# A change to a kernel

A Trainium2 kernel in Tile for eight cores. Each change is traced through the code before it is run; then its result is given, and at the end why.

## The inputs

From the reference program:

~~~python
kernel_name = 'mk_cond_resid_d2_seqx_r4_eb20ec'
~~~

The reference program's inputs, by name, type and shape, before any split over the cores:

~~~text
x: bfloat16 [2, 1024, 256]
cond_1024: bfloat16 [2, 256]
L0_cond_gate_w: bfloat16 [768, 4]
L0_cond_gate_b: bfloat16 [4]
L0_cond_time_w: bfloat16 [256, 8]
L0_cond_time_b: bfloat16 [8]
L0_cond_ew1: bfloat16 [4, 256, 1024]
L0_cond_eb1: bfloat16 [4, 1024]
L0_cond_ew2: bfloat16 [4, 1024, 256]
L0_cond_eb2: bfloat16 [4, 256]
L0_cond_sw1: bfloat16 [256, 1024]
L0_cond_sb1: bfloat16 [1024]
L0_cond_sw2: bfloat16 [1024, 256]
L0_cond_sb2: bfloat16 [256]
L1_cond_W_z: bfloat16 [256, 256]
L1_cond_U_z: bfloat16 [256, 256]
L1_cond_C_z: bfloat16 [256, 256]
L1_cond_b_z: bfloat16 [256]
L1_cond_W_r: bfloat16 [256, 256]
L1_cond_U_r: bfloat16 [256, 256]
L1_cond_C_r: bfloat16 [256, 256]
L1_cond_b_r: bfloat16 [256]
L1_cond_W: bfloat16 [256, 256]
L1_cond_U: bfloat16 [256, 256]
L1_cond_C: bfloat16 [256, 256]
L1_cond_b: bfloat16 [256]
~~~

## The kernel

This version passes the check below.

~~~python
import concourse.bass as bass
import concourse.tile as tile
from concourse import mybir
from concourse.libnrt import PhysicalAddress, get_dma_mask_from_physical, logical_to_physical_core_id
from concourse.masks import make_identity
BF = mybir.dt.bfloat16
F32 = mybir.dt.float32
U32 = mybir.dt.uint32
ALU = mybir.AluOpType
ACT = mybir.ActivationFunctionType
AX = mybir.AxisListType
ET = mybir.EngineType
T = 256
L = 1024
LH = L // 3
H = T // 2
K_ITERS = 9
TOL = 2.0 ** -6
def input_shard_spec():
    return {"x": ("core_a", None, None), "cond_1024": ("core_a", None)}
def kernel(tc: tile.TileContext, ins: dict, outs: list) -> None:
    nc = tc.nc
    groups = [list(range(8))]
    with (
        tc.sbuf_pool(name="const", bufs=1) as const,
        tc.sbuf_pool(name="wts", bufs=1) as wts,
        tc.sbuf_pool(name="work", bufs=4) as work,
        tc.sbuf_pool(name="keep", bufs=1) as keep,
        tc.sbuf_pool(name="st", bufs=2) as st,
    ):
        hbs = [keep.tile([128, 2, T + 2], BF, name=f"hb{i}") for i in range(K_ITERS)]
        bas = [keep.tile([128, 2, H + 1], BF, name=f"ba{i}") for i in range(K_ITERS)]
        flags = keep.tile([8, 1], F32, name="flags")
        xall = keep.tile([128, 8, 2 * T], BF, name="xall")
        vall = keep.tile([128, 8, 6], F32, name="vall")
        every = [keep.tile([128, 4, 256], BF, name=f"every{i}") for i in range(4)]
        with tc.collective(
            replica_groups=groups, sems=K_ITERS + 6,
            shared_outs=[t[:] for t in bas + every + [flags, xall, vall]],
        ) as cc:
            _body(tc, nc, ins, outs, const, wts, work, keep, st, hbs, bas, every, flags, xall, vall, cc)
def _phys(arm, rank):
    return logical_to_physical_core_id(arm.logical - arm.logical % 8 + rank, arm.node_id_4, trn_type="TRN2")
def _address(arm, rank):
    return PhysicalAddress.from_phys(_phys(arm, rank), node_id=arm.node_id_4)
def _engines(arm, src, dst):
    return get_dma_mask_from_physical(_phys(arm, src), _phys(arm, dst))
def _body(tc, nc, ins, outs, const, wts, work, keep, st, hbs, bas, every, flags, xall, vall, cc):
    with tc.psum_pool(name="psg", bufs=1) as psg:
        with tc.manual_schedule(engines={ET.PE, ET.Activation, ET.DVE, ET.Pool, ET.SP}):
            redo, env = _main(tc, nc, ins, outs, const, wts, work, keep, st, psg, hbs, bas, every, flags, cc)
        with tc.If(nc.values_load(redo[0:1, 0:1], min_val=0, max_val=1024) > 0):
            _sequential(nc, tc, outs, keep, st, xall=xall, vall=vall, cc=cc, **env)
def _main(tc, nc, ins, outs, const, wts, work, keep, st, psg, hbs, bas, every, flags, cc):
    wz = const.tile([128, 512], BF, name="wz")
    nc.vector.memset(wz[:], 0.0)
    pid = nc.vector.partition_id()
    chunk = pid % 4
    def ps(i, shape, name, dtype=F32):
        return psg.tile(shape, dtype, name=name, tag=f"b{i}")
    x = ins["x"]
    xa = keep.tile([128, 8, 256], BF, name="xa")
    xr = x[0, :, :].rearrange("(n p) d -> p n d", p=128)
    condb = keep.tile([128, 2], BF, name="condb")
    gw = keep.tile([128, 6, 4], BF, name="gw")
    tw = keep.tile([128, 2, 8], BF, name="tw")
    gtb = keep.tile([1, 12], BF, name="gtb")
    rows2 = [keep.tile([8, 128], BF, name=f"rows2{n}") for n in range(2)]
    ebr = keep.tile([40, 128], BF, name="ebr")
    w1s = [wts.tile([128, 2, 1024], BF, name=f"w1s{e}") for e in range(3)]
    w2s = [wts.tile([128, 8, 256], BF, name=f"w2s{e}") for e in range(3)]
    gwt = {n: wts.tile([128, 2, 256], BF, name=n) for n in
           ["L1_cond_" + a + b for a in "WUC" for b in ("_z", "_r", "")]}
    def load_gate(n):
        nc.sync.dma_start(out=gwt[n][:], in_=ins[n][:, :].rearrange("(k p) d -> p k d", p=128))
    for i in range(2):
        nc.sync.dma_start(out=xa[:, 4 * i : 4 * i + 4], in_=xr[:, 4 * i : 4 * i + 4])
    nc.scalar.dma_start(out=condb[:], in_=ins["cond_1024"][0, :].rearrange("(n p) -> p n", p=128))
    nc.scalar.dma_start(out=gw[:], in_=ins["L0_cond_gate_w"][:, :].rearrange("(n p) e -> p n e", p=128))
    nc.sync.dma_start(out=tw[:], in_=ins["L0_cond_time_w"][:, :].rearrange("(n p) e -> p n e", p=128))
    nc.scalar.dma_start(out=rows2[0][:], in_=ins["L0_cond_sb1"][:].rearrange("(n p) -> n p", p=128))
    nc.gpsimd.dma_start(out=gtb[:, 4:12], in_=ins["L0_cond_time_b"][:].unsqueeze(0))
    nc.gpsimd.dma_start(out=gtb[:, 0:4], in_=ins["L0_cond_gate_b"][:].unsqueeze(0))
    sw1 = ins["L0_cond_sw1"][:, :].rearrange("(k p) h -> p k h", p=128)
    for i in range(2):
        nc.sync.dma_start(out=w1s[0][:, :, i * 512 : (i + 1) * 512], in_=sw1[:, :, i * 512 : (i + 1) * 512])
    nc.sync.dma_start(out=w2s[0][:], in_=ins["L0_cond_sw2"][:, :].rearrange("(k p) d -> p k d", p=128))
    for n in ("C_z", "C", "C_r"):
        load_gate("L1_cond_" + n)
    warm = const.tile([1, 8], F32, name="warm")
    nc.vector.memset(warm[:], 0.0)
    nc.scalar.activation(warm[:], warm[:], ACT.Gelu_apprx_tanh)
    ident = const.tile([128, 128], BF, name="ident")
    make_identity(nc, ident[:])
    ind = const.tile([128, 8, 3], BF, name="ind")
    nc.gpsimd.memset(ind[:], 1.0)
    for t in range(8):
        lo, hi = t * 128, t * 128 + 128
        if lo < LH < hi:
            nc.gpsimd.affine_select(out=ind[:, t, 1:2], in_=ind[:, t, 1:2], compare_op=ALU.is_ge, fill=0.0,
                                    base=LH - lo - 1, pattern=[[0, 1]], channel_multiplier=-1)
        elif LH <= lo and hi <= 2 * LH:
            nc.gpsimd.memset(ind[:, t, 1:2], 0.0)
        elif LH <= lo < 2 * LH:
            nc.gpsimd.affine_select(out=ind[:, t, 1:2], in_=ind[:, t, 1:2], compare_op=ALU.is_ge, fill=0.0,
                                    base=lo - 2 * LH, pattern=[[0, 1]], channel_multiplier=1)
        if hi <= LH:
            nc.gpsimd.memset(ind[:, t, 2:3], 0.0)
        elif lo < LH:
            nc.gpsimd.affine_select(out=ind[:, t, 2:3], in_=ind[:, t, 2:3], compare_op=ALU.is_ge, fill=0.0,
                                    base=lo - LH, pattern=[[0, 1]], channel_multiplier=1)
    g4 = const.tile([40, 3], F32, name="g4")
    nc.gpsimd.memset(g4[:], 1.0)
    for lo, hi, k in ((0, 32, 8), (32, 40, 2)):
        nc.gpsimd.affine_select(out=g4[lo:hi, :], in_=g4[lo:hi, :], compare_op=ALU.is_ge, fill=0.0, base=-k,
                                pattern=[[-k, 3]], channel_multiplier=1)
    nc.gpsimd.dma_start(out=ebr[0:32, :], in_=ins["L0_cond_eb1"][:, :].rearrange("e (n p) -> (e n) p", p=128))
    nc.gpsimd.dma_start(out=ebr[32:40, :], in_=ins["L0_cond_eb2"][:, :].rearrange("e (n p) -> (e n) p", p=128))
    for i, n in enumerate(("L1_cond_b_z", "L1_cond_b_r", "L1_cond_b", "L0_cond_sb2")):
        nc.gpsimd.dma_start(out=rows2[1][2 * i : 2 * i + 2, :], in_=ins[n][:].rearrange("(n p) -> n p", p=128))
    regf = const.tile([128, 2, L], BF, name="regf")
    nc.vector.memset(regf[:], 0.0)
    nc.vector.memset(regf[:, 0, 0:LH], 1.0)
    nc.vector.memset(regf[:, 1, LH:2 * LH], 1.0)
    onef = const.tile([1, 128], F32, name="onef")
    nc.vector.memset(onef[:], 1.0)
    onec = const.tile([128, 1], F32, name="onec")
    nc.vector.memset(onec[:], 1.0)
    ones = const.tile([1, T], BF, name="ones")
    nc.vector.memset(ones[:], 1.0)
    lg8 = keep.tile([1, 8], F32, name="lg8")
    nc.vector.memset(lg8[:, 4:8], -3.0e38)
    one = const.tile([1, 1], BF, name="one")
    nc.vector.memset(one[:], 1.0)
    xo = keep.tile([128, 2, 256], BF, name="xo")
    nc.vector.tensor_copy(xo[:], xa[:, bass.ds(chunk * 2, 2), :])
    def keep_warm(n, cols=512, i=2):
        d = ps(i, [128, 512], "dummy")
        for _ in range(n):
            nc.tensor.matmul(d[:, 0:cols], wz[:, 0:128], wz[:, 0:cols], start=True, stop=True)
    keep_warm(7)
    pg = ps(1, [128, 512], "pg")
    for t in range(8):
        if t == 4:
            keep_warm(1, 128)
        for d in range(2):
            nc.tensor.matmul(pg[:, d * 3 : d * 3 + 3], xa[:, t, d * 128 : (d + 1) * 128], ind[:, t, :],
                             start=(t == 0 and d == 0), stop=(t == 7), skip_group_check=True)
    keep_warm(1, 64)
    pt = ps(3, [128, 1024], "pt", BF)
    for d in range(2):
        for n in range(2):
            nc.tensor.transpose(pt[:, d * 256 + n * 128 : d * 256 + (n + 1) * 128], xo[:, n, d * 128 : (d + 1) * 128], ident[:])
    th = keep.tile([128, 2], F32, name="th")
    nc.scalar.activation(th[:], condb[:], ACT.Tanh, scale=0.5)
    gwf = keep.tile([128, 6, 4], F32, name="gwf")
    nc.scalar.activation(gwf[:, 0:2], gw[:, 0:2], ACT.Copy, scale=1.0 / L)
    nc.scalar.activation(gwf[:, 2:6], gw[:, 2:6], ACT.Copy, scale=1.0 / (L - LH))
    twf = keep.tile([128, 2, 8], F32, name="twf")
    nc.scalar.activation(twf[:], tw[:], ACT.Copy)
    xT = keep.tile([128, 2, T], BF, name="xT")
    for d in range(2):
        nc.scalar.activation(xT[:, d, :], pt[:, d * 256 : (d + 1) * 256], ACT.Copy)
    nc.vector.tensor_scalar(th[:], th[:], 0.5, 0.5, ALU.mult, ALU.add)
    sl = keep.tile([128, 2], F32, name="sl")
    nc.vector.tensor_mul(sl[:], th[:], condb[:])
    sums = keep.tile([128, 6], F32, name="sums")
    nc.vector.tensor_copy(sums[:], pg[:, 0:6])
    pl = ps(0, [128, 512], "pl")
    nc.tensor.matmul(pl[0:1, 0:8], one[:], gtb[:, 4:12], start=True, stop=False)
    for d in range(2):
        nc.tensor.matmul(pl[0:1, 0:8], sl[:, d : d + 1], twf[:, d, :], start=False, stop=(d == 1))
    pl2 = ps(1, [128, 512], "pl2")
    nc.tensor.matmul(pl2[0:1, 0:4], one[:], gtb[:, 0:4], start=True, stop=False)
    for i in range(6):
        d, j = i // 3, i % 3
        nc.tensor.matmul(pl2[0:1, 0:4], sums[:, i : i + 1], gwf[:, j * 2 + d, :], start=False, stop=(i == 5))
    lg = keep.tile([1, 12], F32, name="lg")
    nc.vector.tensor_copy(lg[:, 4:12], pl[0:1, 0:8])
    nc.vector.scalar_tensor_tensor(lg[:, 0:4], lg[:, 4:8], 1.0, pl2[0:1, 0:4], ALU.add, ALU.mult)
    nc.vector.tensor_add(lg8[:, 0:4], lg[:, 0:4], lg[:, 8:12])
    mx = keep.tile([1, 8], F32, name="mx")
    mi = keep.tile([1, 8], U32, name="mi")
    nc.vector.max(mx[:], lg8[:])
    nc.vector.max_index(mi[:], mx[:], lg8[:])
    evs = []
    for j in range(2):
        evs.append(nc.values_load(mi[0:1, j : j + 1], engines=[ET.SP], min_val=0, max_val=3,
                                  skip_runtime_bounds_check_because="the index of a maximum over four experts"))
        w1 = ins["L0_cond_ew1"][bass.ds(evs[j], 1), :, :].rearrange("o (k p) h -> p (o k) h", p=128)
        for q in range(2 - j):
            h = slice(0, 1024) if j else slice(q * 512, q * 512 + 512)
            nc.sync.dma_start(out=w1s[1 + j][:, :, h], in_=w1[:, :, h])
    for j in range(2):
        w2 = ins["L0_cond_ew2"][bass.ds(evs[j], 1), :, :].rearrange("o (k p) d -> p (o k) d", p=128)
        for q in range(1 + j):
            k = slice(q * 4, q * 4 + 4) if j else slice(0, 8)
            nc.sync.dma_start(out=w2s[1 + j][:, k, :], in_=w2[:, k, :])
    for n in ("W_z", "W", "W_r", "U_r", "U_z", "U"):
        load_gate("L1_cond_" + n)
    reg = const.tile([128, 2, T], BF, name="reg")
    nc.vector.tensor_copy(reg[:], regf[:, :, bass.ds(chunk * T, T)])
    cols = keep.tile([128, 16], F32, name="cols")
    yps = [ps(6 + d, [128, T], f"y{d}") for d in range(2)]
    hss = {}
    ecol = keep.tile([128, 2, 10], F32, name="ecol")
    def up(e, q):
        ph = ps(2 + (e * 4 + q) % 4, [128, 2, T], "ph")
        hs = work.tile([128, 2, T], BF, name="hs", bufs=8)
        for i in range(2):
            ht = q * 2 + i
            for k in range(2):
                nc.tensor.matmul(ph[:, i, :], w1s[e][:, k, ht * 128 : (ht + 1) * 128], xT[:, k, :],
                                 start=(k == 0), stop=(k == 1))
        if e == 0 and q == 0:
            ptc = ps(0, [128, 1024], "ptc", BF)
            nc.tensor.transpose(ptc[:, 0:8], rows2[0][:], ident[0:8, 0:8])
            nc.scalar.activation(cols[:, 0:8], ptc[:, 0:8], ACT.Copy)
        for i in range(2):
            ht = q * 2 + i
            bias = cols[:, ht : ht + 1] if e == 0 else ecol[:, e - 1, ht : ht + 1]
            nc.scalar.activation(hs[:, i, :], ph[:, i, :], ACT.Gelu_apprx_tanh, bias=bias)
        if e == 1 and q == 0:
            token_weights()
        if e > 0:
            hw = work.tile([128, 2, T], BF, name="hw", bufs=8)
            nc.vector.tensor_tensor(hw[:], hs[:], wrow[:, e - 1 : e, :].to_broadcast([128, 2, T]), ALU.mult)
            hs = hw
        hss[e, q] = hs
    def down(e, q):
        for i in range(2):
            ht = q * 2 + i
            for d in range(2):
                nc.tensor.matmul(yps[d][:], w2s[e][:, ht, d * 128 : (d + 1) * 128], hss[e, q][:, i, :],
                                 start=(e == 0 and ht == 0), stop=(e == 2 and ht == 7), skip_group_check=True)
    wrow = keep.tile([128, 2, T], BF, name="wrow")
    def token_weights():
        pw = ps(0, [128, 512], "pw")
        nc.tensor.matmul(pw[:, 0:6], onef[:], wv[:].rearrange("o a b -> o (a b)"), start=True, stop=True)
        ws = keep.tile([128, 3, 2], F32, name="ws")
        nc.vector.tensor_copy(ws[:].rearrange("p a b -> p (a b)"), pw[:, 0:6])
        for j in range(2):
            nc.vector.tensor_scalar(wrow[:, j], reg[:, 0], ws[:, 1, j : j + 1], ws[:, 0, j : j + 1], ALU.mult, ALU.add)
        for j in range(2):
            nc.vector.scalar_tensor_tensor(wrow[:, j], reg[:, 1], ws[:, 2, j : j + 1], wrow[:, j], ALU.mult, ALU.add)
    up(0, 0)
    e4 = keep.tile([1, 4], F32, name="e4")
    nc.vector.tensor_scalar(e4[:], mx[:, 0:4], mx[:, 0:1], None, ALU.subtract)
    nc.scalar.activation(e4[:], e4[:], ACT.Tanh, scale=0.5)
    up(0, 1)
    mif = keep.tile([1, 2], BF, name="mif")
    nc.vector.tensor_copy(mif[:], mi[:, 0:2])
    eid = const.tile([40, 1], F32, name="eid")
    nc.vector.reduce_sum(eid[:], g4[:], axis=AX.X)
    hot = const.tile([40, 10], F32, name="hot")
    nc.vector.memset(hot[:], 0.0)
    for lo, hi, a, b in ((0, 32, 0, 8), (32, 40, 8, 10)):
        nc.vector.tensor_reduce(hot[lo:hi, a:b], ident[lo:hi, lo:hi].rearrange("p (e n) -> p n e", e=4), AX.X, ALU.add)
    up(0, 2)
    pi = ps(1, [128, 512], "pi")
    nc.tensor.matmul(pi[:, 0:2], ones[:, 0:128], mif[:], start=True, stop=True)
    eq = keep.tile([40, 2], F32, name="eq")
    nc.vector.tensor_scalar(eq[:], pi[0:40, 0:2], eid[:, 0:1], None, ALU.is_equal)
    pe = ps(1, [128, 512], "pe")
    den = keep.tile([1, 4], F32, name="den")
    nc.vector.tensor_scalar(den[:], e4[:], -1.0, 1.0, ALU.mult, ALU.add)
    se = keep.tile([40, 2, 10], BF, name="se")
    for j in range(2):
        nc.vector.tensor_scalar(se[:, j, :], hot[:], eq[:, j : j + 1], None, ALU.mult)
    nc.vector.reciprocal(den[:], den[:])
    wv = keep.tile([1, 3, 2], F32, name="wv")
    for h, e in ((1, 2.0), (2, 1.0)):
        nc.vector.tensor_scalar(wv[:, h, :], mif[:], e, -1.0, ALU.is_equal, ALU.mult)
    nc.vector.scalar_tensor_tensor(e4[:], e4[:], 1.0, den[:], ALU.add, ALU.mult)
    ssum = keep.tile([1, 2], F32, name="ssum")
    nc.vector.reduce_sum(ssum[:, 0:1], e4[:], axis=AX.X)
    nc.vector.reciprocal(ssum[:, 0:1], ssum[:, 0:1])
    nc.vector.tensor_scalar(e4[:], e4[:], ssum[:, 0:1], None, ALU.mult)
    nc.vector.tensor_scalar(ssum[:, 1:2], e4[:, 0:1], e4[:, 1:2], 1e-8, ALU.add, ALU.add)
    nc.vector.reciprocal(ssum[:, 1:2], ssum[:, 1:2])
    nc.vector.tensor_scalar(wv[:, 0, :], e4[:, 0:2], ssum[:, 1:2], None, ALU.mult)
    for h in (1, 2):
        nc.vector.tensor_mul(wv[:, h, :], wv[:, h, :], wv[:, 0, :])
    up(0, 3)
    down(0, 0)
    down(0, 1)
    nc.tensor.matmul(pe[:, 0:20], ebr[:], se[:].rearrange("p a b -> p (a b)"), start=True, stop=True)
    nc.scalar.activation(ecol[:].rearrange("p a b -> p (a b)"), pe[:, 0:20], ACT.Copy)
    down(0, 2)
    down(0, 3)
    for q in range(4):
        up(1, q)
        if q == 1:
            ptb = ps(0, [128, 1024], "ptb", BF)
            nc.tensor.transpose(ptb[:, 0:8], rows2[1][:], ident[0:8, 0:8])
            pv = ps(1, [128, 512], "pv")
            vb = keep.tile([128, 6], F32, name="vb")
            vbh = keep.tile([128, 6], BF, name="vbh")
            for g, n in ((0, "L1_cond_C_z"), (2, "L1_cond_C"), (1, "L1_cond_C_r")):
                for m in range(2):
                    for k in range(2):
                        nc.tensor.matmul(pv[:, g * 2 + m : g * 2 + m + 1], gwt[n][:, k, m * 128 : (m + 1) * 128],
                                         condb[:, k : k + 1], start=(k == 0), stop=(k == 1))
            nc.scalar.activation(cols[:, 8:16], ptb[:, 0:8], ACT.Copy)
            nc.vector.tensor_add(vb[:], pv[:, 0:6], cols[:, 8:14])
            nc.vector.tensor_copy(vbh[:], vb[:])
    xb = keep.tile([128, 2, T], F32, name="xb")
    for d in range(2):
        nc.gpsimd.tensor_scalar(xb[:, d], wrow[:, 0], ecol[:, 0, 8 + d : 9 + d], cols[:, 14 + d : 15 + d], ALU.mult, ALU.add)
    nc.gpsimd.tensor_add(xb[:], xb[:], xT[:])
    for q in range(4):
        up(2, q)
        if q:
            down(1, q - 1)
    for d in range(2):
        nc.vector.scalar_tensor_tensor(xb[:, d], wrow[:, 1], ecol[:, 1, 8 + d : 9 + d], xb[:, d], ALU.mult, ALU.add)
    nc.scalar.activation(warm[:], warm[:], ACT.Sigmoid)
    down(1, 3)
    x1 = keep.tile([128, 2, T], BF, name="x1")
    for q in range(4):
        down(2, q)
    for c in range(2):
        for d in range(2):
            h = slice(c * H, (c + 1) * H)
            nc.vector.tensor_add(x1[:, d, h], yps[d][:, h], xb[:, d, h])
    Uz, Ur, U = gwt["L1_cond_U_z"], gwt["L1_cond_U_r"], gwt["L1_cond_U"]
    xg = [keep.tile([128, 2, 2, H], BF, name=f"xg{g}") for g in range(3)]
    at = [keep.tile([128, 2, H + 1], F32, name=f"a{i}") for i in range(2)]
    def bank(g, i):
        return ps((2 if g == 0 else 4) + i, [128, 2, H], f"p{g}{i}")
    def ubanks(it):
        return [ps(6 * i + max(it - 1, 0) % 2, [128, 2, H], f"pu{i}") for i in range(2)]
    def small(name):
        return [st.tile([128, 2, H], BF, name=f"{name}{i}") for i in range(2)]
    def scan(hb, bt, i, m):
        nc.vector.tensor_tensor_scan(hb[:, m, i * H : (i + 1) * H + 1], at[i][:, m, :], bt[:, m, :], 0.0, ALU.mult, ALU.add)
    def half(name):
        return st.tile([128, 2, H + 1], BF, name=name)
    def carry(hb, bt, m):
        nc.scalar.activation(bt[:, m, 0:1], hb[:, m, H : H + 1], ACT.Copy)
    pz = [bank(0, i) for i in range(2)]
    pr = [bank(1, i) for i in range(2)]
    pu = ubanks(0)
    hh, zz, bt = small("hh"), small("zz"), [bas[0], half("bb")]
    nc.gpsimd.memset(bas[0][:, :, 0:1], 0.0)
    for i in range(2):
        nc.gpsimd.memset(at[i][:, :, 0:1], 0.0)
    nil = const.tile([128, 1], BF, name="nil")
    nc.gpsimd.memset(nil[:], 0.0)
    def inject(p, x):
        nc.tensor.matmul(p, ident[:], x, start=True, stop=False, skip_group_check=True)
    def offset(p, g):
        inject(p[:], vbh[:, 2 * g : 2 * g + 2].unsqueeze(2).to_broadcast([128, 2, H]))
    def project(p, n, i):
        for k in range(2):
            for m in range(2):
                nc.tensor.matmul(p[:, m, :], gwt[n][:, k, m * 128 : (m + 1) * 128], x1[:, k, i * H : (i + 1) * H],
                                 start=False, stop=(k == 1), skip_group_check=True)
    def hmm(p, w, src, ks=(0, 1)):
        for k in ks:
            for m in range(2):
                nc.tensor.matmul(p[:, m, :], w[:, k, m * 128 : (m + 1) * 128], src(k), start=False, stop=(k == 1),
                                 skip_group_check=True)
    def gates(i):
        return bank(1, i), bank(0, i)
    def xcopy(g, i, p):
        nc.scalar.activation(xg[g][:, i], p[:], ACT.Copy)
    px = ps(1, [128, 2, H], "px")
    offset(pz[0], 0)
    offset(pu[0], 2)
    project(pz[0], "L1_cond_W_z", 0)
    project(pu[0], "L1_cond_W", 0)
    offset(pz[1], 0)
    project(pz[1], "L1_cond_W_z", 1)
    offset(pu[1], 2)
    project(pu[1], "L1_cond_W", 1)
    offset(pr[0], 1)
    project(pr[0], "L1_cond_W_r", 0)
    offset(pr[1], 1)
    project(pr[1], "L1_cond_W_r", 1)
    offset(px, 1)
    project(px, "L1_cond_W_r", 0)
    for i in range(2):
        nc.scalar.activation(at[i][:, :, 1:], pz[i][:], ACT.Sigmoid, scale=-1.0)
        (nc.gpsimd if i else nc.vector).tensor_scalar(zz[i][:], at[i][:, :, 1:], -1.0, 1.0, ALU.mult, ALU.add)
        nc.scalar.activation(hh[i][:], pu[i][:], ACT.Tanh)
        xcopy(2 * i, 0, (pz, pu)[i][0])
    for i in range(2):
        for m in range(2):
            nc.vector.tensor_tensor(bt[i][:, m, 1:], zz[i][:, m, :], hh[i][:, m, :], ALU.mult)
        for m in range(2):
            scan(hbs[0], bt[i], i, m)
            if i == 0:
                nc.scalar.activation(xg[1][:, 1, m, :], pr[1][:, m, :], ACT.Copy)
                carry(hbs[0], bt[1], m)
    g = [(pr[i], pz[i]) for i in range(2)]
    mine = [keep.tile([128, 256], BF, name=f"mine{n}") for n in range(2)]
    for it in range(1, K_ITERS):
        hb, ho = hbs[it], hbs[it - 1]
        more = it < K_ITERS - 1
        r, rh, hh, zz, bt = small("r"), small("rh"), small("hh"), small("zz"), [bas[it], half("bb")]
        def bmul(i):
            for m in range(2):
                nc.vector.tensor_tensor(bt[i][:, m, 1:], zz[i][:, m, :], hh[i][:, m, :], ALU.mult)
        def old(i):
            return lambda k: ho[:, k, i * H : (i + 1) * H]
        def send():
            for arm in tc.SwitchCoreId([ET.Pool], n=256):
                rank = arm.logical % 8
                to = rank - rank % 4 + (rank + 1) % 4
                pa = _address(arm, to)
                for m in range(2):
                    cc.remote_dma(bt[0][:, m, 0:1], nil[:] if rank % 4 == 3 else ho[:, m, T : T + 1], remote_sem=cc.sems[it - 1],
                                  pid=pa.pnc, routing_id=pa.rid, dma_engine_mask=_engines(arm, rank, to))
            cc.wait_inc(cc.sems[it - 1], 32, acquire=[bt[0][:, :, 0:1]])
        (pr0, pz0), (pr1, pz1) = g
        def reset(i, p):
            for m in range(2):
                nc.scalar.activation(r[i][:, m, :], p[:, m, :], ACT.Sigmoid)
            for m in range(2):
                nc.vector.tensor_tensor(rh[i][:, m, :], r[i][:, m, :], ho[:, m, i * H : (i + 1) * H], ALU.mult)
        def update(i, p):
            nc.scalar.activation(at[i][:, :, 1:], p[:], ACT.Sigmoid, scale=-1.0)
            nc.gpsimd.tensor_scalar(zz[i][:], at[i][:, :, 1:], -1.0, 1.0, ALU.mult, ALU.add)
        def candidate(i):
            hmm(pu[i], U, lambda k: rh[i][:, k, :])
            for m in range(2):
                nc.scalar.activation(hh[i][:, m, :], pu[i][:, m, :], ACT.Tanh)
        hmm(pr0, Ur, old(0))
        reset(0, pr0)
        hmm(pz0, Uz, old(0))
        send()
        update(0, pz0)
        if it == 1:
            nc.vector.tensor_copy(xg[0][:, 1], pz1[:])
            nc.vector.tensor_copy(xg[2][:, 1], pu[1][:])
        else:
            inject(pu[1][:], xg[2][:, 1])
        hmm(pr1, Ur, old(1), (0,))
        if it > 1:
            inject(pz1[:], xg[0][:, 1])
        hmm(pr1, Ur, old(1), (1,))
        reset(1, pr1)
        candidate(0)
        bmul(0)
        hmm(pz1, Uz, old(1))
        update(1, pz1)
        if it == 1:
            xcopy(1, 0, px)
        if more:
            g, pn = [gates(i) for i in range(2)], ubanks(it + 1)
            if it > 1:
                inject(g[0][0][:], xg[1][:, 0])
        candidate(1)
        if more:
            if it == 1:
                inject(g[0][0][:], xg[1][:, 0])
            inject(g[0][1][:], xg[0][:, 0])
            inject(g[1][0][:], xg[1][:, 1])
            inject(pn[0][:], xg[2][:, 0])
            pu = pn
        else:
            pf = [bank(1, n) for n in range(2)]
            for n in range(2):
                for d in range(2):
                    nc.tensor.matmul(pf[n][:, d, :], x1[:, d, n * 128 : (n + 1) * 128], ident[:],
                                     start=(d == 0), stop=False, skip_group_check=True)
        def finish(n):
            for d in range(2):
                nc.tensor.matmul(pf[n][:, d, :], hb[:, d, 1 + n * 128 : 1 + (n + 1) * 128], ident[:],
                                 start=False, stop=(d == 1), skip_group_check=True)
            nc.scalar.activation(mine[n][:], pf[n][:].rearrange("p a b -> p (a b)"), ACT.Copy)
        for m in range(2):
            scan(hb, bt[0], 0, m)
            carry(hb, bt[1], m)
        if not more:
            finish(0)
        bmul(1)
        for m in range(2):
            scan(hb, bt[1], 1, m)
        if not more:
            finish(1)
    hf = hbs[K_ITERS - 1]
    ov = outs[0][:, :, :].rearrange("b (r n p) d -> p b r n d", p=128, n=2)
    js = K_ITERS - 1
    for arm in tc.SwitchCoreId([ET.Pool, ET.SP], n=256):
        rank = arm.logical % 8
        pa = _address(arm, 0)
        for i in range(4):
            n, b = i // 2, i % 2
            if rank // 4 == b:
                cc.remote_dma(every[i][:, rank % 4, :], mine[n][:], remote_sem=cc.sems[js + i], pid=pa.pnc,
                              routing_id=pa.rid, dma_engine_mask=_engines(arm, rank, 0))
        if rank == 0:
            for i in range(4):
                n, b = i // 2, i % 2
                inc = sum(bin(_engines(arm, r, 0)).count("1") for r in range(b * 4, b * 4 + 4))
                cc.wait_inc(cc.sems[js + i], inc, acquire=[every[i][:]])
                nc.sync.dma_start(out=ov[:, b, :, n, :], in_=every[i][:])
    hp_ = hbs[K_ITERS - 2]
    df = keep.tile([128, 2, T], BF, name="df")
    nc.vector.tensor_tensor(df[:], hf[:, :, 1 : T + 1], hp_[:, :, 1 : T + 1], ALU.subtract)
    mxd = keep.tile([128, 2], F32, name="mxd")
    nc.vector.tensor_reduce(mxd[:, 0:1], df[:].rearrange("p a b -> p (a b)"), AX.X, ALU.max, apply_absolute_value=True)
    nc.vector.tensor_scalar(mxd[:, 1:2], mxd[:, 0:1], TOL, None, ALU.is_gt)
    pc = ps(6, [128, 132], "pc")
    nc.tensor.matmul(pc[0:1, 0:1], mxd[:, 1:2], onec[:], start=True, stop=True)
    fl = keep.tile([1, 1], F32, name="fl")
    nc.vector.tensor_copy(fl[:], pc[0:1, 0:1])
    inc = cc.remote_dma_broadcast_einops(flags[:], fl[:], remote_sem=cc.sems[js + 4], repeat="R p c -> S (R p) c")
    cc.wait_inc(cc.sems[js + 4], inc, acquire=[flags[:]])
    pc2 = ps(7, [128, 132], "pc2")
    nc.tensor.matmul(pc2[0:1, 0:1], flags[:], onec[0:8, :], start=True, stop=True)
    redo = keep.tile([1, 1], mybir.dt.int32, name="redo")
    nc.vector.tensor_copy(redo[:], pc2[0:1, 0:1])
    return redo, dict(bank=bank, gwt=gwt, x1=x1, vb=vb, ident=ident, js=js + 5)
def _sequential(nc, tc, outs, keep, st, bank, gwt, x1, vb, xall, vall, ident, cc, js):
    for j, (dst, src) in enumerate(((xall, x1[:].rearrange("p d t -> p (d t)")), (vall, vb[:]))):
        inc = cc.remote_dma_broadcast_einops(dst[:], src, remote_sem=cc.sems[js + j], repeat="R p c -> S p R c")
        cc.wait_inc(cc.sems[js + j], inc, acquire=[dst[:]])
    xs = keep.tile([128, 2, 2, L], BF, name="xs")
    for r in range(8):
        nc.vector.tensor_copy(xs[:, :, r // 4, (r % 4) * T : (r % 4 + 1) * T], xall[:, r, :].rearrange("p (d t) -> p d t", d=2))
    vs = keep.tile([128, 6, 2], F32, name="vs")
    for b in range(2):
        nc.vector.tensor_copy(vs[:, :, b], vall[:, 4 * b, :])
    h = keep.tile([128, 2, 2], F32, name="hseq")
    nc.vector.memset(h[:], 0.0)
    hq = keep.tile([128, 2, 2], BF, name="hseqb")
    nc.vector.memset(hq[:], 0.0)
    hs = keep.tile([128, 2, 2, L], BF, name="hsall")
    S = 2
    with tc.For_i(0, L // S, 1) as blk:
        xb = st.tile([128, 2, 2, S], BF, name="xblk")
        nc.vector.tensor_copy(xb[:], xs[:, :, :, bass.ds(blk * S, S)])
        ob = st.tile([128, 2, 2, S], BF, name="oblk")
        for t in range(S):
            p = bank(0, t % 2)
            pq = p[:].rearrange("p a b -> p (a b)")[:, 0:12].rearrange("p (g b) -> p g b", b=2)
            for g, (w, u) in enumerate((("L1_cond_W_z", "L1_cond_U_z"), ("L1_cond_W_r", "L1_cond_U_r"), ("L1_cond_W", None))):
                for m in range(2):
                    ops = [(gwt[w][:, k, m * 128 : (m + 1) * 128], xb[:, k, :, t]) for k in range(2)]
                    if u:
                        ops += [(gwt[u][:, k, m * 128 : (m + 1) * 128], hq[:, k, :]) for k in range(2)]
                    for n, (lhs, rhs) in enumerate(ops):
                        nc.tensor.matmul(pq[:, g * 2 + m, :], lhs, rhs, start=(n == 0), stop=(n == len(ops) - 1))
            pre = st.tile([128, 6, 2], F32, name="pre")
            nc.vector.tensor_add(pre[:], pq, vs[:])
            zr = st.tile([128, 4, 2], F32, name="zr")
            nc.scalar.activation(zr[:], pre[:, 0:4, :], ACT.Sigmoid)
            rh = st.tile([128, 2, 2], BF, name="rhs")
            nc.vector.tensor_mul(rh[:], zr[:, 2:4, :], h[:])
            p2 = bank(1, t % 2)
            pu = p2[:].rearrange("p a b -> p (a b)")[:, 0:4].rearrange("p (m b) -> p m b", b=2)
            for m in range(2):
                for k in range(2):
                    nc.tensor.matmul(pu[:, m, :], gwt["L1_cond_U"][:, k, m * 128 : (m + 1) * 128], rh[:, k, :],
                                     start=(k == 0), stop=(k == 1))
            hn = st.tile([128, 2, 2], F32, name="hn")
            nc.vector.tensor_add(hn[:], pu, pre[:, 4:6, :])
            nc.scalar.activation(hn[:], hn[:], ACT.Tanh)
            nc.vector.tensor_sub(hn[:], hn[:], h[:])
            nc.vector.tensor_mul(hn[:], hn[:], zr[:, 0:2, :])
            nc.vector.tensor_add(h[:], h[:], hn[:])
            nc.vector.tensor_copy(hq[:], h[:])
            nc.vector.tensor_copy(ob[:, :, :, t], h[:])
        nc.vector.tensor_copy(hs[:, :, :, bass.ds(blk * S, S)], ob[:])
    with tc.For_i(0, 8, 1) as n:
        xo = st.tile([128, 2, 2, 2, 128], BF, name="xoseq")
        for j, src in enumerate((xs, hs)):
            nc.vector.tensor_copy(xo[:, j].rearrange("p d b t -> p (d b) t"),
                                  src[:].rearrange("p d b t -> p (d b) t")[:, :, bass.ds(n * 128, 128)])
        for b in range(2):
            po = bank(0, b)
            for d in range(2):
                for j in range(2):
                    nc.tensor.matmul(po[:, d, :], xo[:, j, d, b, :], ident[:],
                                     start=(d == 0 and j == 0), stop=(j == 1), skip_group_check=True)
            o = st.tile([128, 256], BF, name="oseq")
            nc.scalar.activation(o[:], po[:].rearrange("p a b -> p (a b)"), ACT.Copy)
            nc.sync.dma_start(out=outs[0][b, bass.ds(n * 128, 128), :], in_=o[:])
~~~

## The check

Each version is built for the chip and then run in the instruction-level simulator with its race detector on. The run must end, and the outputs must be finite and agree with the reference within bounds. A version can fail by a data race, a semaphore race, a deadlock, NaN or inf, wrong values, a read of memory that it has not written, or a refusal by the build. The simulator fills memory that was never written with NaN and refuses most reads of bytes that still belong to an earlier tile. Tile gives a tile its slot at its first write; tiles of one tag take their slots in the order in which the code first writes them, while other ready work may be reordered; a deadlock over slots is found when the kernel is built.

## Change 1, to the kernel above

~~~diff
--- before.py
+++ after.py
@@ -333,7 +333,7 @@
     def small(name):
         return [st.tile([128, 2, H], BF, name=f"{name}{i}") for i in range(2)]
     def scan(hb, bt, i, m):
-        nc.vector.tensor_tensor_scan(hb[:, m, i * H : (i + 1) * H + 1], at[i][:, m, :], bt[:, m, :], 0.0, ALU.mult, ALU.add)
+        (nc.gpsimd if m == 1 and i == 0 else nc.vector).tensor_tensor_scan(hb[:, m, i * H : (i + 1) * H + 1], at[i][:, m, :], bt[:, m, :], 0.0, ALU.mult, ALU.add)
     def half(name):
         return st.tile([128, 2, H + 1], BF, name=name)
     def carry(hb, bt, m):
~~~

### Trace

1. The diff has one hunk, in `scan`. The instruction `tensor_tensor_scan(hb[:, m, i*H:(i+1)*H+1], at[i][:, m, :], bt[:, m, :], 0.0, mult, add)` goes to `nc.gpsimd` when m == 1 and i == 0, and otherwise stays on `nc.vector`. Buffers: `hbs[it]` columns 0..128 of plane 1 (BF16), `at[0]` plane 1 (F32, 129 columns), `bas[it]` plane 1 (BF16, 129 columns). No semaphore, tag, PSUM bank or shape changes.

2. Count of moved instructions. `scan(hbs[0], bt[i], i, m)` runs once with (0, 1) at it = 0, and `scan(hb, bt[0], 0, m)` once per trip for it = 1..8. Nine scans move to Pool, and 27 of 36 stay on DVE.

3. Memory legality. `hbs` and `bas` come from `keep`, and so does `at`; all three are SBUF. The rule that GpSimd cannot touch PSUM is therefore not met. The two sources and output are 129 elements per partition on 128 partitions, so sizes agree.

4. Are the inputs written before the Pool scan at it = 0? `bas[0][:, :, 0:1]` and `at[i][:, :, 0:1]` are set by `nc.gpsimd.memset`. `at[0][:, :, 1:]` comes from the Sigmoid on ACT, and `bt[0][:, m, 1:]` from the DVE multiply. All 129 columns are filled, and each producer on another engine is an access that dependency tracking sees on these tiles.

5. Middle trip, it = 4. Pool order is: `send()` with its remote DMAs, `cc.wait_inc(cc.sems[3], 32, acquire=[bt[0][:, :, 0:1]])`, `update(0)`, `update(1)`, the scan of m = 1. Column 0 of `bas[4]` arrives under that acquire, ahead of the scan on Pool itself. The scan then needs `bmul(0)` from DVE. Its consumer is `carry(hb, bt[1], 1)` on ACT, reading column 128.

6. Can this order close a cycle? DVE issues `bmul(0)` before `bmul(1)`. `update(1)` on Pool needs ACT's Sigmoid on `pz1`, which depends on the input projection and the previous hidden state, not on this trip's scans. ACT's two carries follow the scans; DVE's `scan(hb, bt[1], 1, 1)` waits for the second. The next `send` reads `ho[:, m, T:T+1]`, written by that DVE scan, from a Pool instruction issued after the moved scan. The chain runs forward at it = 1, 4 and 8; no loop.

7. Is the shared column a race? The i = 0 scan writes columns 0..128 and the i = 1 scan writes 128..256 of the same plane, so column 128 has a Pool write and then a DVE write. The carry's copy stands between them: DVE needs `bt[1][:, 1, 0:1]`, which ACT makes after reading column 128. With `at` = 0 there, the same value is rewritten. At it = 8, `finish(0)` reads columns 1..128 after the Pool scan; Tile tracks that read-after-write.

8. Pool neighbours: `update(1)` writes `zz[1]`, a different tile. Where the scan reads what Pool wrote earlier, Tile tracks the read-after-write, and `bas` column 0 sits behind the wait. The DVE–Pool port lock costs time only.

9. Is the instruction one that Pool has? A scan is a recurrence along the free dimension, not a plain elementwise add. The Trainium skill's Vector engine page lists `tensor_tensor_scan` among the Vector instructions whose SBUF inputs are compared by the back end. The GPSIMD page's operations are memset, `tensor_copy`, `tensor_tensor`, `iota`, partition-axis reduction, gather/scatter and DMA; a scan is not among them, though that list is not said to be complete. The unchanged code gives Pool only memset, `affine_select`, `tensor_scalar`, `tensor_add` and DMAs; every scan was on DVE. This leaves engine legality unconfirmed by any printed line, with the printed support pointing to DVE alone.

10. Weighing: ordering, initialisation, deadlock and values all close (steps 4 to 8). The one open place is step 9: an opcode placed on an engine with no evidence of supporting it. If it is refused, that happens at the build, before any other outcome. The expected result is a build refusal on the Pool scan, with a pass as the alternative if Pool accepts the opcode.

Verdict before the run: the build refuses it (chance of passing: 33 in 100).

### Result

The version was refused by the build.

~~~text
ValueError: I-630: Engine Pool is invalid for TensorScalarPtr instruction. Must be DVE. A tensor_tensor_scan runs only on the Vector engine (DVE), and the compiler refuses the program. Use nc.vector.tensor_tensor_scan
~~~

## Why change 1 failed

Another version passed the same check. Against the failing version:

~~~diff
--- before.py
+++ after.py
@@ -333,7 +333,7 @@
     def small(name):
         return [st.tile([128, 2, H], BF, name=f"{name}{i}") for i in range(2)]
     def scan(hb, bt, i, m):
-        (nc.gpsimd if m == 1 and i == 0 else nc.vector).tensor_tensor_scan(hb[:, m, i * H : (i + 1) * H + 1], at[i][:, m, :], bt[:, m, :], 0.0, ALU.mult, ALU.add)
+        nc.vector.tensor_tensor_scan(hb[:, m, i * H : (i + 1) * H + 1], at[i][:, m, :], bt[:, m, :], 0.0, ALU.mult, ALU.add)
     def half(name):
         return st.tile([128, 2, H + 1], BF, name=name)
     def carry(hb, bt, m):
@@ -486,17 +486,19 @@
     for arm in tc.SwitchCoreId([ET.Pool, ET.SP], n=256):
         rank = arm.logical % 8
         pa = _address(arm, 0)
-        for i in range(4):
-            n, b = i // 2, i % 2
-            if rank // 4 == b:
+        if rank:
+            for n in range(2):
+                i = n * 2 + rank // 4
                 cc.remote_dma(every[i][:, rank % 4, :], mine[n][:], remote_sem=cc.sems[js + i], pid=pa.pnc,
                               routing_id=pa.rid, dma_engine_mask=_engines(arm, rank, 0))
-        if rank == 0:
-            for i in range(4):
-                n, b = i // 2, i % 2
-                inc = sum(bin(_engines(arm, r, 0)).count("1") for r in range(b * 4, b * 4 + 4))
-                cc.wait_inc(cc.sems[js + i], inc, acquire=[every[i][:]])
-                nc.sync.dma_start(out=ov[:, b, :, n, :], in_=every[i][:])
+        else:
+            for n in range(2):
+                nc.sync.dma_start(out=ov[:, 0, 0, n, :], in_=mine[n][:])
+                for b in range(2):
+                    i, lo = n * 2 + b, 1 - b
+                    inc = sum(bin(_engines(arm, r, 0)).count("1") for r in range(b * 4 + lo, b * 4 + 4))
+                    cc.wait_inc(cc.sems[js + i], inc, acquire=[every[i][:]])
+                    nc.sync.dma_start(out=ov[:, b, lo:4, n, :], in_=every[i][:, lo:4, :])
     hp_ = hbs[K_ITERS - 2]
     df = keep.tile([128, 2, T], BF, name="df")
     nc.vector.tensor_tensor(df[:], hf[:, :, 1 : T + 1], hp_[:, :, 1 : T + 1], ALU.subtract)
~~~

The changed line `(nc.gpsimd if m == 1 and i == 0 else nc.vector).tensor_tensor_scan(...)` issues the scan of plane m = 1, half i = 0 on the Pool engine. The message names exactly that: "Engine Pool is invalid for TensorScalarPtr instruction. Must be DVE", and adds that a `tensor_tensor_scan` runs only on the Vector engine. The condition is true once in the first pass (`hbs[0]`) and once in each of the eight trips `it` = 1..8, so nine instructions carry the wrong engine; any one of them is enough for the refusal.

The operands play no part: `hbs`, `at` and `bas` are all SBUF tiles, and the same operands with `nc.vector` build.

The rule comes from the message. The skill pages treat the scan as a Vector instruction.

In the passing version the first hunk puts every scan back on `nc.vector`, which removes the cause. The second hunk rearranges the output sends and does not bear on the refusal.

On a chip. The build refuses this version, so no program exists and nothing reaches a chip.

The trace in hindsight. Step 9 decided it: the scan appears among Vector instructions. It rested partly on inference; the message settles that doubt. Step 2 recounts correctly: 9 scans on Pool, 27 of 36 on DVE.

Step 5 is false where it lists `cc.wait_inc(cc.sems[3], 32, ...)` among the instructions in Pool's order: by default `cc.wait_inc` executes nothing on Pool; the scan, as a later reader of the acquired buffer, would wait for the count. Step 8's "`bas` column 0 sits behind the wait" holds in that sense.

To carry over. When a change moves an instruction to another engine, check that the engine has that instruction before tracing order and data; a `tensor_tensor_scan` is accepted on the Vector engine only.
